# A change to a kernel

A Trainium2 kernel in raw Bass. Each change is traced through the code before it is run; then its result is given, and at the end why.

## The inputs

From the reference program:

~~~python
kernel_name = 'mk_audio_tower_d1_tok_aud1d768_r4_e2d1c7'
~~~

The reference program's inputs, by name, type and shape:

~~~text
x: float32 [64, 20000]
L0_tok_mel_filters: float32 [40, 51]
L0_tok_dct: float32 [13, 40]
L0_tok_w_proj: float32 [13, 192]
L0_tok_b_proj: float32 [192]
L0_attn_Wq: float32 [192, 192]
L0_attn_Wk: float32 [192, 192]
L0_attn_Wv: float32 [192, 192]
L0_attn_Wo: float32 [192, 192]
L0_attn_proj: float32 [64, 16]
L0_ffn_Wqk: float32 [192, 384]
L0_ffn_bqk: float32 [384]
L0_ffn_Wv: float32 [3, 192, 64]
L0_ffn_bv: float32 [3, 64]
L0_ffn_conv_w: float32 [64, 1, 3]
L0_ffn_conv_b: float32 [64]
L0_ffn_glob: float32 [4, 64]
L0_ffn_pos_bias: float32 [64, 64]
L0_ffn_Wg1: float32 [192, 32]
L0_ffn_bg1: float32 [32]
L0_ffn_Wg2: float32 [32, 3]
L0_ffn_bg2: float32 [3]
L0_ffn_Wp: float32 [192, 192]
L0_ffn_bp: float32 [192]
~~~

## The kernel

This version passes the check below. Parts that the changes do not touch are left out, as marked.

~~~python
import itertools
import concourse.bass as bass
from concourse import mybir
from contextlib import ExitStack
BATCH, AUDIO = 64, 20000
FRAME, STEP = 100, 160
S = 1 + (AUDIO - FRAME) // STEP
NFFT = FRAME // 2 + 1
NPOW = FRAME
NMEL, NMFCC, DIM = 40, 13, 192
NY = NMFCC + 1
NL = 3 * NMEL
KP = NL + 2
HW = DIM + NY
HEADS, DH, M = 12, 16, 64
HH = HEADS // 2
NE, HD = 3, 64
NH = 32
FW = 3 * DIM + NH
SP = S + 1
KT = DIM // 2
G = 4
NG = BATCH // G
LN_EPS = 1e-5
LOG_EPS = 1e-6
LN_1E4 = 9.210340371976184
NEG = -1e30
PAIRS = [(0, 0), (0, 1), (0, 2), (1, 0), (1, 1), (2, 0)]
KY = len(PAIRS) * NY
KB = 3 * HEADS
KZ = KY + KB
ZW = 2 * KZ
def audio_tower(nc, ins, out):
    fp32, bf16, f32r = mybir.dt.float32, mybir.dt.bfloat16, mybir.dt.float32r
    ALU, ACT, AX = mybir.AluOpType, mybir.ActivationFunctionType, mybir.AxisListType.X
    ctx = ExitStack()
    def sb(name, shape, dt=fp32):
        return ctx.enter_context(nc.sbuf_tensor(name, shape, dt))
    def sem(name):
        return ctx.enter_context(nc.semaphore(name))
    with ctx:
# ... lines 42 to 78 left out
        def tmp(name, shape, dt=fp32):
            return own.enter_context(nc.sbuf_tensor(name, shape, dt))
# ... lines 81 to 99 left out
        bank = [ctx.enter_context(nc.psum_tensor(f"bank{i}", [128, 512], fp32)) for i in range(8)]
# ... lines 101 to 123 left out
        def rep(x, lo, n):
            return a6[:, x, lo:lo + n]
# ... lines 126 to 131 left out
        NC = len(chunks)
# ... lines 133 to 135 left out
        def issue(eng, half):
            for n, (dst, src) in enumerate(loads):
                if n % 2 == half:
                    eng.dma_start(dst, src).then_inc(w_in if n < len(first) else w_later, 16)
        with nc.Block() as block:
            @block.sync
            def _(sp):
                issue(sp, 0)
                sp.wait_ge(heads_b, 1)
                sp.dma_start(w_ke[KY:KZ, :], headsb[:, :]).then_inc(heads_in, 16)
                sp.wait_ge(c_x2, NC)
                sp.dma_start(w_qe[0:KB, :], headsb[:, :]).then_inc(heads_in, 16)
            @block.scalar
            def _(act):
                issue(act, 1)
                for n in range(NC + 1):
                    if n < NC:
                        rows = chunks[n][2]
                        act.wait_ge(c_pe, n + 1)
                        if n >= 2:
                            act.wait_ge(c_x1, n - 1)
                        nc.scalar.activation(part[0][n % 2][0:rows, :], bank[4 + n % 4][0:rows, 0:HH * M], ACT.Copy)\
                            .then_inc(c_p0, 1)
                    if n > 0:
                        c = n - 1
                        rows = chunks[c][2]
                        act.wait_ge(c_x1, c + 1)
                        if c >= 2:
                            act.wait_ge(c_x2, c - 1)
                        nc.scalar.activation(part[1][c % 2][0:rows, :], rest[c % 2][0:rows, :], ACT.Copy).then_inc(c_p1, 1)
            @block.gpsimd
            def _(pool):
                nc.gpsimd.memset(a6[:, :, :], 0.0).then_inc(s_pool, 1)
                nc.gpsimd.memset(yk_all[:, :, :, :], 0.0).then_inc(s_pool, 1)
                pool.wait_ge(s_pool, 2)
                nc.gpsimd.memset(yk_all[:, :, 0, NY:NY + 1], 1.0)
                nc.gpsimd.memset(onesb[:, :], 1.0)
                nc.gpsimd.memset(ones[:, :], 1.0)
                nc.gpsimd.memset(log_eps[:, :], LOG_EPS)
                nc.gpsimd.memset(neg_half[:, :], -0.5)
                pool.wait_ge(w_in, 16 * len(first))
                nc.gpsimd.tensor_copy(headsb[:, :], heads[:, :]).then_inc(heads_b, 1)
            @block.tensor
            def _(pe):
                pe.wait_ge(w_in, 16 * len(first))
                nc.tensor.matmul(bank[0][0:KP, 0:DIM], dctx[:, :], wpb[:, :], start=True, stop=True)\
                    .then_inc(s_pe, 1)
                pe.wait_ge(s_dve, 1)
                for t in range(2):
                    last = nc.tensor.transpose(bank[1][0:KT, t * NY:(t + 1) * NY],
                                               wpc[:, t * KT:(t + 1) * KT], ident[0:NY, 0:NY])
                last.then_inc(s_pe, 1)
                pe.wait_ge(s_dve, 2)
                for n in range(6):
                    w = wv_a if n >= 4 else wqk_a
                    c = (n % 2 if n >= 4 else n) * KT
                    for t in range(2):
                        last = nc.tensor.matmul(bank[2][0:KT, n * NY:(n + 1) * NY], w[:, t, c:c + KT],
                                                wpcT[:, t, :], start=(t == 0), stop=(t == 1))
                last.then_inc(s_pe, 1)
                pe.wait_ge(s_dve, 3)
                for half in range(2):
                    last = nc.tensor.matmul(bank[3][0:HH * NY, half * DIM:(half + 1) * DIM], avT[:, half, :],
                                            wo_a[:, half, :], start=True, stop=True)
                last.then_inc(s_pe, 1)
                for n, (dst, cols, rows, later_rows, terms) in enumerate(chunks):
                    if n >= 4:
                        pe.wait_ge(c_x1, n - 3)
                    for t, (l, r) in enumerate(terms):
                        last = nc.tensor.matmul(bank[4 + n % 4][0:rows, 0:HH * M], l, r, start=(t == 0),
                                                stop=(t == len(terms) - 1))
                    last.then_inc(c_pe, 1)
            @block.vector
            def _(dve):
                link = Chain(dve, sem("setup_chain"))
                dve.wait_ge(w_in, 16 * len(first))
                link(nc.vector.reduce_sum(wrow[:, 0:1], wpb[:, :], AX))
                link(nc.vector.tensor_scalar(wrow[:, 1:2], wrow[:, 0:1], 1.0 / DIM, None, ALU.mult))
                link(nc.vector.tensor_scalar(wpc[:, :], wpb[:, :], wrow[:, 1:2], None, ALU.subtract))
                nc.vector.engine_nop().then_inc(s_dve, 1)
                dve.wait_ge(s_pe, 1)
                link(nc.vector.tensor_copy(pd[:, 0:DIM], bank[0][0:KP, 0:DIM]))
                dve.wait_ge(s_pe, 2)
                link(nc.vector.tensor_copy(wpcT[:, :, :], bank[1][0:KT, 0:2 * NY].rearrange("p (t n) -> p t n", t=2)))
                for t in range(2):
                    link(nc.vector.tensor_copy(
                        wpcT6[:, t, :].rearrange("p (r n) -> p r n", n=NY),
                        wpcT[:, t:t + 1, :].broadcast_to([KT, len(PAIRS), NY])))
                nc.vector.engine_nop().then_inc(s_dve, 1)
                dve.wait_ge(s_pe, 3)
                dve.wait_ge(s_pool, 2)
                for n in range(4):
                    src = bank[2][0:KT, n * NY:(n + 1) * NY].rearrange("p (r n) -> p r n", r=1)
                    link(nc.vector.tensor_scalar(
                        a6[:, n, KB:KB + KY].rearrange("p (r n) -> p r n", n=NY),
                        src.broadcast_to([KT, len(PAIRS), NY]), 0.5, None, ALU.mult))
                for n in range(2):
                    src = bank[2][0:KT, (4 + n) * NY:(5 + n) * NY].rearrange("p (r n) -> p r n", r=1)
                    link(nc.vector.tensor_tensor(
                        avT[:, n, :].rearrange("p (r n) -> p r n", n=NY),
                        src.broadcast_to([KT, HH, NY]), blk[:, :].rearrange("p (r n) -> p r n", n=NY), ALU.mult))
                nc.vector.engine_nop().then_inc(s_dve, 1)
                dve.wait_ge(s_pe, 4)
                link(nc.vector.tensor_copy(w_vo[:, :, :], bank[3][0:HH * NY, 0:2 * DIM].rearrange("p (t n) -> p t n", t=2)))
                nc.vector.engine_nop().then_inc(s_dve, 1)
                for n in range(NC + 1):
                    if n < NC:
                        rows, later_rows = chunks[n][2], chunks[n][3]
                        dve.wait_ge(c_p0, n + 1)
                        if n >= 2:
                            dve.wait_ge(c_x2, n - 1)
                        nc.vector.scalar_tensor_tensor(rest[n % 2][0:rows, :], part[0][n % 2][0:rows, :], later_rows[0:rows, 0:1],
                                                       bank[4 + n % 4][0:rows, 0:HH * M], ALU.mult, ALU.add).then_inc(c_x1, 1)
                    if n > 0:
                        dst, cols, rows, later_rows, _ = chunks[n - 1]
                        dve.wait_ge(c_p1, n)
                        nc.vector.scalar_tensor_tensor(dst[0:rows, cols], part[1][(n - 1) % 2][0:rows, :], later_rows[0:rows, 1:2],
                                                       rest[(n - 1) % 2][0:rows, :], ALU.mult, ALU.add).then_inc(c_x2, 1)
                dve.wait_ge(w_later, 16 * len(later))
                link(nc.vector.tensor_copy(pdh[:, :], pd[:, :]))
                nc.vector.scalar_tensor_tensor(pdr[:, :], pdh[:, :], less_e[:, 1:2], pd[:, :], ALU.mult, ALU.add)
                nc.vector.tensor_copy(identb[:, :], ident[:, :])
                nc.vector.tensor_copy(causalb[:, :, :],
                                      causal[:, :].rearrange("p (e s) -> p e s", e=1).broadcast_to([S, NE, S]))
# ... lines 260 to 264 left out
    def __init__(self, eng, done):
        self.eng, self.done, self.count = eng, done, 0
    def __call__(self, instruction):
        self.count += 1
        instruction.then_inc(self.done, 1)
        self.eng.wait_ge(self.done, self.count)
def pipeline(eng, step, items, unroll, skew, peel=0):
    first = -(-max(skew, peel) // unroll)
    for t in range(first * unroll):
        step(t, t % unroll, t // unroll)
    with eng.Fori(first, items // unroll) as i:
        for j in range(unroll):
            step(i * unroll + j, j, i)
    for t in range(items, items + skew):
        step(t, t % unroll, t // unroll)
def there(t, items):
    return not isinstance(t, int) or 0 <= t < items
def wait(eng, s, n):
    if not isinstance(n, int) or n > 0:
        eng.wait_ge(s, n)
COUNTS = itertools.count()
def wait_apart(eng, s, n, *others):
    if isinstance(n, int):
        for x in (*others, (s, n)):
            wait(eng, *x)
        return
    with eng.register(f"count{next(COUNTS)}") as r:
        eng.reg_add(r, n, 0)
        for x in others:
            wait(eng, *x)
        eng.wait_ge(s, 1)
        eng.wait_ge(s, r)
def with_exitstack_sb(phase):
    def run(nc, sem, *rest):
        with ExitStack() as own:
            phase(nc, lambda name, shape, dt=mybir.dt.float32: own.enter_context(nc.sbuf_tensor(name, shape, dt)),
                  sem, *rest)
    return run
@with_exitstack_sb
def tokens(nc, sb, sem, bank, ins, out, v):
    fp32, bf16, f32r = mybir.dt.float32, mybir.dt.bfloat16, mybir.dt.float32r
    ALU, ACT = mybir.AluOpType, mybir.ActivationFunctionType
# ... lines 307 to 312 left out
    T = G * S
# ... lines 314 to 323 left out
    yrest = sb("yrest", [S, G, NY])
    bp0, bp1 = sb("bp0", [3, DIM + NH], bf16), sb("bp1", [3, DIM + NH], bf16)
    brest = sb("brest", [3, DIM + NH])
    x_in = [sem(f"x_in{i}") for i in range(2)]
    p_xT, p_dft, p_mel, p_hy, p_ysT = (sem(n) for n in ("p_xT", "p_dft", "p_mel", "p_hy", "p_ysT"))
    a_xT, a_pow, a_log, a_h = (sem(n) for n in ("a_xT", "a_pow", "a_log", "a_h"))
    d_stat, d_y, d_ysT, d_var, d_aggr, d_log = (sem(n) for n in ("d_stat", "d_y", "d_ysT", "d_var", "d_aggr", "d_log"))
    g_rstd, g_yk = sem("g_rstd"), sem("g_yk")
    B_XT, B_DFT, B_MEL, B_HY, B_YST = bank[0], bank[1], bank[2], bank[3:5], bank[5]
    SKEW = 7
    frames = ins["x"].rearrange("b (f s) -> f b s", s=STEP)
    def gsl(t):
        return bass.ds(t * G, G)
    with nc.Block() as block:
        @block.sync
        def _(sp):
            def step(t, j, i):
                if there(t, NG):
                    wait(sp, p_xT, t - 1)
                    sp.dma_start(xg[j][:, :, :], frames[:, gsl(t), 0:FRAME]).then_inc(x_in[j], 16)
            pipeline(sp, step, NG, 2, 0, peel=2)
            sp.wait_ge(heads_in, 32)
        @block.tensor
        def _(pe):
            def step(t, j, i):
                if there(t, NG):
                    wait(pe, x_in[j], (t - j) * 8 + 16)
                    wait(pe, a_xT, t)
                    for b in range(G):
                        last = nc.tensor.transpose(B_XT[0:FRAME, b * S:(b + 1) * S], xg[j][:, b, :], ident[0:S, 0:S])
                    last.then_inc(p_xT, 1)
                if there(t - 1, NG):
                    wait(pe, a_xT, t)
                    wait(pe, a_pow, t - 1)
                    nc.tensor.matmul(B_DFT[0:NPOW, 0:T], dft[:, :], xT[1 - j][:, :], start=True, stop=True)\
                        .then_inc(p_dft, 1)
                if there(t - 2, NG):
                    wait(pe, a_pow, t - 1)
                    wait(pe, a_log, t - 2)
                    nc.tensor.matmul(B_MEL[0:NL, 0:T], mel2[:, :], power[j][:, :], start=True, stop=True)\
                        .then_inc(p_mel, 1)
                if there(t - 3, NG):
                    wait(pe, d_log, t - 2)
                    wait(pe, a_h, t - 3)
                    for b in range(G):
                        last = nc.tensor.matmul(B_HY[b // 2][0:S, (b % 2) * HW:(b % 2 + 1) * HW],
                                                logEp[1 - j][:, b, 0:S], pdr[:, :], start=True, stop=True)
                    last.then_inc(p_hy, 1)
                if there(t - 6, NG):
                    wait(pe, d_y, 5 * (t - 5))
                    wait(pe, d_ysT, t - 6)
                    for b in range(G):
                        last = nc.tensor.matmul(B_YST[0:KY, b * S:(b + 1) * S], zt_all[:, (t - 6) * G + b, KB:KB + KY],
                                                identb[0:S, 0:S], start=True, stop=True)
                    last.then_inc(p_ysT, 1)
            pipeline(pe, step, NG, 2, SKEW)
        @block.scalar
        def _(act):
            def step(t, j, i):
                if there(t, NG):
                    wait(act, p_xT, t + 1)
                    wait(act, p_dft, t - 1)
                    nc.scalar.activation(xT[j][:, :], B_XT[0:FRAME, 0:T], ACT.Copy).then_inc(a_xT, 1)
                if there(t - 1, NG):
                    wait(act, p_dft, t)
                    wait(act, p_mel, t - 2)
                    nc.scalar.activation(power[1 - j][:, :], B_DFT[0:NPOW, 0:T], ACT.Square).then_inc(a_pow, 1)
                if there(t - 2, NG):
                    wait(act, p_mel, t - 1)
                    wait(act, d_log, t - 3)
                    for x in (logE, logEh):
                        last = nc.scalar.activation(x[j][:, :, :], B_MEL[0:NL, 0:T].rearrange("p (b s) -> p b s", b=G), ACT.Ln,
                                                    bias=log_eps[0:NL, :])
                    last.then_inc(a_log, 1)
                if there(t - 3, NG):
                    wait(act, p_hy, t - 2)
                    for half in range(2):
                        last = nc.scalar.activation(
                            h_all[:, bass.ds((t - 3) * G + 2 * half, 2), :],
                            B_HY[half][0:S, 0:2 * HW].rearrange("p (b n) -> p b n", b=2), ACT.Copy)
                    last.then_inc(a_h, 1)
            pipeline(act, step, NG, 2, SKEW)
        @block.gpsimd
        def _(pool):
            def step(t, j, i):
                if there(t - 4, NG):
                    u = j
                    wait_apart(pool, d_var, t - 3)
                    nc.gpsimd.tensor_tensor(rstd[u][:, :], vare[u][:, :], neg_half[0:S, :], ALU.pow).then_inc(g_rstd, 1)
                if there(t - 6, NG):
                    z = zt_all[:, gsl(t - 6), KB:KB + KY].rearrange("p b (r n) -> p b r n", n=NY)
                    wait_apart(pool, d_y, 5 * (t - 5))
                    nc.gpsimd.tensor_copy(yk_all[:, gsl(t - 6), :, 0:NY], z[:, :, 1::2, :]).then_inc(g_yk, 1)
            pipeline(pool, step, NG, 2, SKEW)
        @block.vector
        def _(dve):
            def step(t, j, i):
                u = 1 - j
                if there(t - 3, NG):
                    wait(dve, a_log, t - 2)
                    wait(dve, p_hy, t - 4)
                    nc.vector.scalar_tensor_tensor(logEp[u][0:NL, :, 0:S], logEh[u][:, :, :], less_e[0:NL, 0:1],
                                                   logE[u][:, :, :], ALU.mult, ALU.add).then_inc(d_log, 1)
                v, c = t - 4, t - 5
                if there(c, NG):
                    y = y_all[:, gsl(c), :]
                    y4 = y_all[:, gsl(c), :].rearrange("p b (r n) -> p b r n", r=1)
                    r4 = yrest[:, :, :].rearrange("p b (r n) -> p b r n", r=1)
                    z = zt_all[:, gsl(c), KB:KB + KY].rearrange("p b (r n) -> p b r n", n=NY)
                def moments(b):
                    return nc.vector.bn_stats(stats[j][:, b, :], h_all[:, v * G + b, 0:DIM])
                if there(v, NG):
                    wait(dve, a_h, v + 1)
                    moments(0)
                if there(c, NG):
                    wait(dve, g_rstd, c + 1)
                    nc.vector.tensor_tensor(y, h_all[:, gsl(c), DIM:HW],
                                            rstd[1 - j][:, :].rearrange("p (b n) -> p b n", n=1).broadcast_to([S, G, NY]),
                                            ALU.mult).then_inc(d_y, 1)
                if there(v, NG):
                    moments(1)
                if there(c, NG):
                    wait(dve, d_y, 5 * c + 1)
                    nc.vector.tensor_copy(z[:, :, 0:3, :], y4.broadcast_to([S, G, 3, NY])).then_inc(d_y, 1)
                if there(v, NG):
                    moments(2)
                if there(c, NG):
                    wait(dve, d_y, 5 * c + 2)
                    nc.vector.tensor_tensor(yrest[:, :, :], y, z[:, :, 0, :], ALU.subtract).then_inc(d_y, 1)
                if there(v, NG):
                    moments(3).then_inc(d_stat, 1)
                if there(c, NG):
                    wait(dve, d_y, 5 * c + 3)
                    nc.vector.tensor_copy(z[:, :, 3:5, :], r4.broadcast_to([S, G, 2, NY])).then_inc(d_y, 1)
                if there(v, NG):
                    wait_apart(dve, d_stat, v + 1)
                    for b in range(G):
                        last = nc.vector.bn_aggr(mv[j][:, b, :], stats[j][:, b, :])
                    last.then_inc(d_aggr, 1)
                if there(c, NG):
                    wait(dve, d_y, 5 * c + 4)
                    nc.vector.tensor_tensor(z[:, :, 5, :], yrest[:, :, :], z[:, :, 3, :], ALU.subtract).then_inc(d_y, 1)
                if there(v, NG):
                    wait(dve, d_aggr, v + 1)
                    wait(dve, g_rstd, v - 1)
                    nc.vector.tensor_scalar(vare[j][:, :], mv[j][:, :, 1], LN_EPS, None, ALU.add).then_inc(d_var, 1)
                if there(t - 6, NG):
                    wait(dve, p_ysT, t - 5)
                    nc.vector.tensor_copy(ysT_all[:, gsl(t - 6), :],
                                          B_YST[0:KY, 0:T].rearrange("p (b n) -> p b n", b=G)).then_inc(d_ysT, 1)
            link = Chain(dve, sem("f_parts"))
            for i in range(2):
                link(nc.vector.tensor_copy(
                    logEp[i][:, :, :], ones[0:KP, 0:SP].rearrange("p (b s) -> p b s", b=1).broadcast_to([KP, G, SP])))
            link(nc.vector.tensor_copy(f_wh[:, :, :], f_w[:, :, :]))
            link(nc.vector.tensor_tensor(f_wl[:, :, :], f_w[:, :, :], f_wh[:, :, :], ALU.subtract))
            link(nc.vector.tensor_copy(bp0[:, :], f_bvg[:, :]))
            link(nc.vector.scalar_tensor_tensor(brest[:, :], bp0[:, :], less_b[:, 0:1], f_bvg[:, :], ALU.mult, ALU.add))
            link(nc.vector.tensor_copy(bp1[:, :], brest[:, :]))
            link(nc.vector.scalar_tensor_tensor(f_bparts[:, :], bp1[:, :], less_b[:, 1:2], brest[:, :], ALU.mult, ALU.add))
            pipeline(dve, step, NG, 2, SKEW)
@with_exitstack_sb
def attention(nc, sb, sem, bank, ins, out, v):
    fp32, bf16 = mybir.dt.float32, mybir.dt.bfloat16
    ALU, ACT, AX = mybir.AluOpType, mybir.ActivationFunctionType, mybir.AxisListType.X
    ident, identb, ones = v["ident"], v["identb"], v["ones"]
    w_raw, w_q0, w_qe, w_ke, w_vo = v["w_raw"], v["w_q0"], v["w_qe"], v["w_ke"], v["w_vo"]
    h_all, zt_all, ysT_all, yk_all, onesb, bd = (v[n] for n in ("h_all", "zt_all", "ysT_all", "yk_all", "onesb", "bd"))
    f16 = mybir.dt.float16
    HALF = HH * M
    R1 = NY + 1
    mx_all = sb("mx_all", [S, BATCH, 2 * HEADS])
    dg_all = sb("dg_all", [S, BATCH, 2 * HEADS])
    mxk = sb("mxk", [S, G * HEADS])
    stab = sb("stab", [G * HEADS, 1])
    stabd = sb("stabd", [G * HEADS, G * HEADS])
    off0 = sb("off0", [S, G, 2 * HEADS])
    off = sb("off", [S, G, 2, HEADS])
    orest = sb("orest", [S, G, 2, HEADS])
    sq = [sb(f"sq{i}", [S, 2 * DIM]) for i in range(2)]
    zT = [sb(f"zT{i}", [KZ, 2, S], bf16) for i in range(2)]
    kf = [sb(f"kf{i}", [S, HEADS * M]) for i in range(2)]
    kh = [sb(f"kh{i}", [S, HEADS * M], f16) for i in range(2)]
    kl = [sb(f"kl{i}", [S, HEADS * M], f16) for i in range(2)]
    qf = [sb(f"qf{i}", [128, HH, S]) for i in range(2)]
    qh = [sb(f"qh{i}", [128, HH, 128], f16) for i in range(4)]
    ql = [sb(f"ql{i}", [128, HH, 128], f16) for i in range(4)]
    csum = sb("csum", [128, HH * R1])
    cbd = [sb(f"cbd{i}", [128, HH, 2, R1]) for i in range(2)]
    crest = [sb(f"crest{i}", [128, HH, 2, R1]) for i in range(2)]
    cpart = [[sb(f"cpart{p}{i}", [128, HH, 2, R1], bf16) for p in range(3)] for i in range(4)]
    rden = [sb(f"rden{i}", [S, HEADS]) for i in range(2)]
    rn = [sb(f"rn{i}", [S, HEADS * NY]) for i in range(2)]
    rnT = [sb(f"rnT{i}", [HH * NY, 2, S]) for i in range(2)]
    names = ["raw", "dash", "mxT", "stab", "z", "ek", "eq", "ctx", "num", "numT", "proj"]
    p = {n: sem(f"p_{n}") for n in names}
    a = {n: sem(f"a_{n}") for n in ("sq", "ek", "eq", "z", "c1", "c2", "numT")}
    d = {n: sem(f"d_{n}") for n in ("dg", "max", "mxk", "stab", "off", "csum", "cbd", "crest", "ql", "rden", "num", "h")}
    g = {n: sem(f"g_{n}") for n in ("kl", "ql", "c3", "off", "zero")}
    B_RAW, B_M, B_X, B_T, B_C, B_R = bank[0], bank[1:3], bank[3:5], bank[5], bank[6], bank[7]
    QD = 3
    Z, KQ, CT, NU, TR, PR = 6, 7, 8, 10, 11, 12
    with nc.Block() as block:
        @block.tensor
        def _(pe):
            pe.wait_ge(g["zero"], 8)
            def dash(t, c):
                w = (w_q0, w_ke)[c // 2]
                wait(pe, d["max"], 4 * t + c - 1)
                nc.tensor.matmul(B_M[c % 2][0:S, 0:HALF], ysT_all[:, t, :], w[0:KY, (c % 2) * HALF:(c % 2 + 1) * HALF],
                                 start=True, stop=True).then_inc(p["dash"], 1)
            def step(t, j, i):
                if there(t, BATCH):
                    dash(t, 0)
                    dash(t, 1)
                    wait(pe, a["sq"], t)
                    wait(pe, d["h"], t - PR)
                    nc.tensor.matmul(B_RAW[0:S, 0:2 * DIM], ysT_all[:, t, :], w_raw[:, :], start=True, stop=True)\
                        .then_inc(p["raw"], 1)
                b = t - KQ
                if there(b, BATCH):
                    wait(pe, a["z"], b + 1)
                    for half in range(2):
                        wait(pe, a["eq"], 2 * b - 1 + half)
                        nc.tensor.matmul(B_X[half][0:S, 0:HALF], zT[(j - KQ) % 2][:, 1, :],
                                         w_ke[:, half * HALF:(half + 1) * HALF], start=True, stop=True)\
                            .then_inc(p["ek"], 1)
                b = t - Z
                if there(b, BATCH):
                    wait(pe, g["off"], b - (j - Z) % G + G)
                    wait(pe, a["z"], b)
                    if j == 0 and there(t - 4, BATCH):
                        wait(pe, d["stab"], 2 * i - 1)
                    if j == 1 and there(t - 5, BATCH):
                        wait(pe, d["off"], 3 * i)
                    for n, lo in enumerate((0, KB)):
                        last = nc.tensor.matmul(B_T[0:KZ, n * S:(n + 1) * S], zt_all[:, b, lo:lo + KZ], identb[0:S, 0:S],
                                                start=True, stop=True)
                    last.then_inc(p["z"], 1)
                if there(t, BATCH):
                    dash(t, 2)
                    dash(t, 3)
                b = t - CT
                if there(b, BATCH):
                    wait(pe, g["kl"], b + 1)
                    wait(pe, a["numT"], b - 3)
                    y = yk_all[:, bass.ds(b, 1), :, :].rearrange("p b r n -> p b (r n)")
                    nc.tensor.matmul(B_C[:, 0:HH * 3 * R1], onesb[0:S, :], y.broadcast_to([S, HH, 3 * R1]),
                                     start=True, stop=False, skip_group_check=True)
                    for n in range(HH):
                        for x in (kh, kl):
                            last = nc.tensor.matmul(B_C[:, n * 3 * R1:(n + 1) * 3 * R1],
                                                    x[(j - CT) % 2][:, n * 128:(n + 1) * 128], y[:, 0, :],
                                                    start=False, stop=(x is kl), skip_group_check=True)
                    last.then_inc(p["ctx"], 1)
                b = t - KQ
                if there(b, BATCH):
                    for half in range(2):
                        wait(pe, a["ek"], 2 * b + 1 + half)
                        for n in range(3):
                            f = (3 * half + n) * 128
                            last = nc.tensor.matmul(B_X[half][:, n * S:(n + 1) * S], w_qe[:, f:f + 128],
                                                    zT[(j - KQ) % 2][:, 0, :], start=True, stop=True)
                        last.then_inc(p["eq"], 1)
                b = t - NU
                if there(b, BATCH):
                    wait(pe, d["ql"], b + 1)
                    wait(pe, g["ql"], b + 1)
                    wait(pe, g["c3"], b + 1)
                    wait(pe, d["num"], b)
                    c = cpart[(j - NU) % 4]
                    for r in range(3):
                        nc.tensor.matmul(B_R[:, 0:HH * 2 * R1], onesb[:, :], c[r][:, :, :, :].rearrange("p n w r -> p (n w r)"),
                                         start=(r == 0), stop=False, skip_group_check=True)
                    for n in range(HH):
                        for x in (qh, ql):
                            for r in range(3):
                                last = nc.tensor.matmul(B_R[:, n * 2 * R1:(n + 1) * 2 * R1], x[(j - NU) % 4][:, n, :],
                                                        c[r][:, n, :, :].rearrange("p w r -> p (w r)"), start=False,
                                                        stop=(x is ql and r == 2), skip_group_check=True)
                    last.then_inc(p["num"], 1)
                b = t - TR
                if there(b, BATCH):
                    wait(pe, d["num"], b + 1)
                    if there(t - CT, BATCH):
                        wait(pe, d["csum"], t - CT + 1)
                    else:
                        wait(pe, a["numT"], b)
                    for n in range(2):
                        last = nc.tensor.transpose(B_C[0:HH * NY, n * S:(n + 1) * S],
                                                   rn[(j - TR) % 2][:, n * HH * NY:(n + 1) * HH * NY], ident[0:S, 0:S])
                    last.then_inc(p["numT"], 1)
                b = t - PR
                if there(b, BATCH):
                    wait(pe, a["numT"], b + 1)
                    wait(pe, a["sq"], t + 1 if there(t, BATCH) else BATCH)
                    wait(pe, d["h"], b)
                    for n in range(2):
                        last = nc.tensor.matmul(B_RAW[0:S, 0:DIM], rnT[(j - PR) % 2][:, n, :], w_vo[:, n, :],
                                                start=(n == 0), stop=(n == 1))
                    last.then_inc(p["proj"], 1)
                if j == 3 and there(t, BATCH):
                    if there(t - Z, BATCH):
                        wait(pe, a["z"], t - Z + 1)
                    wait_apart(pe, d["mxk"], i + 1)
                    nc.tensor.transpose(B_T[0:G * HEADS, 0:S], mxk[:, :], ident[0:S, 0:S]).then_inc(p["mxT"], 1)
                if j == 0 and there(t - 4, BATCH):
                    wait(pe, d["stab"], 2 * i)
                    if there(t - Z, BATCH):
                        wait(pe, a["z"], t - Z + 1)
                    nc.tensor.matmul(B_T[0:S, 0:G * HEADS], ones[0:G * HEADS, 0:S], stabd[:, :], start=True, stop=True)\
                        .then_inc(p["stab"], 1)
            pipeline(pe, step, BATCH, 4, PR, peel=PR + 1)
        @block.scalar
        def _(act):
            def step(t, j, i):
                if there(t, BATCH):
                    wait(act, p["raw"], t + 1)
                    wait(act, d["dg"], t - 1)
                    nc.scalar.activation(sq[j % 2][:, :], B_RAW[0:S, 0:2 * DIM], ACT.Square, scale=0.5).then_inc(a["sq"], 1)
                b = t - KQ
                if there(b, BATCH):
                    wait(act, p["ctx"], b - 1)
                    for half in range(2):
                        wait(act, p["ek"], 2 * b + 1 + half)
                        for x in (kf, kh):
                            last = nc.scalar.activation(x[(j - KQ) % 2][:, half * HALF:(half + 1) * HALF],
                                                        B_X[half][0:S, 0:HALF], ACT.Exp)
                        last.then_inc(a["ek"], 1)
                b = t - Z
                if there(b, BATCH):
                    wait(act, p["z"], b + 1)
                    wait(act, p["eq"], 2 * (b - 1))
                    nc.scalar.activation(zT[(j - Z) % 2][:, :, :], B_T[0:KZ, 0:2 * S].rearrange("p (n s) -> p n s", n=2),
                                         ACT.Copy).then_inc(a["z"], 1)
                b = t - KQ
                if there(b, BATCH):
                    wait(act, p["num"], b - 3)
                    wait(act, d["ql"], b - 1)
                    wait(act, g["ql"], b - 1)
                    for half in range(2):
                        wait(act, p["eq"], 2 * b + 1 + half)
                        for x in (qf[(j - KQ) % 2][:, 3 * half:3 * half + 3, :], qh[(j - KQ) % 4][:, 3 * half:3 * half + 3, 0:S]):
                            last = nc.scalar.activation(x, B_X[half][:, 0:3 * S].rearrange("p (n s) -> p n s", n=3), ACT.Exp)
                        last.then_inc(a["eq"], 1)
                for b, n, src, made, done in ((t - CT, 0, cbd, d["cbd"], a["c1"]), (t - CT - 1, 1, crest, d["crest"], a["c2"])):
                    if there(b, BATCH):
                        wait(act, made, b + 1)
                        wait(act, p["num"], b - 3)
                        nc.scalar.activation(cpart[(j - CT - n) % 4][n][:, :, :, :], src[(j - CT - n) % 2][:, :, :, :], ACT.Copy)\
                            .then_inc(done, 1)
                b = t - TR
                if there(b, BATCH):
                    wait(act, p["numT"], b + 1)
                    wait(act, p["proj"], b - 1)
                    nc.scalar.activation(rnT[(j - TR) % 2][:, :, :], B_C[0:HH * NY, 0:2 * S].rearrange("p (n s) -> p n s", n=2),
                                         ACT.Copy).then_inc(a["numT"], 1)
            pipeline(act, step, BATCH, 4, PR, peel=PR + 1)
        @block.vector
        def _(dve):
            def step(t, j, i):
                if j == 0 and there(t - 4, BATCH):
                    wait(dve, p["mxT"], i)
                    nc.vector.reduce_max(stab[:, :], B_T[0:G * HEADS, 0:S], AX).then_inc(d["stab"], 1)
                    wait(dve, d["stab"], 2 * i - 1)
                    nc.vector.tensor_scalar(stabd[:, :], ident[0:G * HEADS, 0:G * HEADS], stab[:, 0:1], None, ALU.mult)\
                        .then_inc(d["stab"], 1)
                if j == 1 and there(t - 5, BATCH):
                    grp = bass.ds(t - 5, G)
                    wait(dve, g["off"], t - 5)
                    nc.vector.tensor_scalar(off0[:, :, :], dg_all[:, grp, :], -0.5, LN_1E4, ALU.mult, ALU.add)\
                        .then_inc(d["off"], 1)
                    wait(dve, d["off"], 3 * i - 2)
                    nc.vector.tensor_tensor(off[:, :, 0, :], off0[:, :, 0:HEADS], mx_all[:, grp, 0:HEADS], ALU.subtract)\
                        .then_inc(d["off"], 1)
                    wait(dve, p["stab"], i)
                    nc.vector.tensor_tensor(off[:, :, 1, :], off0[:, :, HEADS:2 * HEADS],
                                            B_T[0:S, 0:G * HEADS].rearrange("p (b h) -> p b h", b=G), ALU.subtract)\
                        .then_inc(d["off"], 1)
                b = t - CT - 1
                if there(b, BATCH):
                    u = (j - CT - 1) % 2
                    wait(dve, g["c3"], b - 1)
                    wait(dve, a["c1"], b + 1)
                    nc.vector.tensor_tensor(crest[u][:, :, :, :], cbd[u][:, :, :, :], cpart[(j - CT - 1) % 4][0][:, :, :, :],
                                            ALU.subtract).then_inc(d["crest"], 1)
                if there(t, BATCH):
                    for c in range(4):
                        wait(dve, p["dash"], 4 * t + 1 + c)
                        nc.vector.reduce_max(mx_all[:, t, c * HH:(c + 1) * HH],
                                             B_M[c % 2][0:S, 0:HALF].rearrange("p (h m) -> p h m", m=M), AX)\
                            .then_inc(d["max"], 1)
                    wait(dve, a["sq"], t + 1)
                    nc.vector.reduce_sum(dg_all[:, t, :], sq[j % 2][:, :].rearrange("p (h d) -> p h d", d=DH), AX)\
                        .then_inc(d["dg"], 1)
                if j == 3 and there(t, BATCH):
                    wait_apart(dve, d["max"], 4 * t + 4)
                    wait(dve, p["mxT"], i)
                    nc.vector.tensor_copy(mxk[:, :].rearrange("p (b h) -> p b h", b=G),
                                          mx_all[:, bass.ds(t - 3, G), HEADS:2 * HEADS]).then_inc(d["mxk"], 1)
                b = t - CT
                if there(b, BATCH):
                    wait(dve, p["ctx"], b + 1)
# ... lines 727 to 730 left out
                    wait(dve, a["c1"], b - 1)
                    nc.vector.tensor_tensor(cbd[(j - CT) % 2][:, :, :, :],
                                            csum[:, :].rearrange("p (n w r) -> p n w r", n=HH, w=1).broadcast_to([128, HH, 2, R1]),
                                            bd[:, :].rearrange("p (n w r) -> p n w r", n=1, r=1).broadcast_to([128, HH, 2, R1]),
                                            ALU.mult).then_inc(d["cbd"], 1)
                b = t - NU
                if there(b, BATCH):
                    u = (j - NU) % 2
                    num = B_R[0:S, 0:HEADS * R1].rearrange("p (h r) -> p h r", h=HEADS)
                    wait(dve, p["num"], b + 1)
# ... lines 741 to 743 left out
                    nc.vector.tensor_tensor(rn[u][:, :].rearrange("p (h r) -> p h r", h=HEADS), num[:, :, 0:NY],
                                            rden[u][:, :].rearrange("p (h r) -> p h r", r=1).broadcast_to([S, HEADS, NY]),
                                            ALU.mult).then_inc(d["num"], 1)
                b = t - KQ
                if there(b, BATCH):
                    wait(dve, a["eq"], 2 * b + 2)
                    wait(dve, p["num"], b - 3)
                    nc.vector.tensor_tensor(ql[(j - KQ) % 4][:, 0:QD, 0:S], qf[(j - KQ) % 2][:, 0:QD, :],
                                            qh[(j - KQ) % 4][:, 0:QD, 0:S], ALU.subtract).then_inc(d["ql"], 1)
                b = t - PR
                if there(b, BATCH):
                    wait(dve, p["proj"], b + 1)
                    nc.vector.tensor_tensor(h_all[:, b, 0:DIM], B_RAW[0:S, 0:DIM], h_all[:, b, 0:DIM], ALU.add)\
                        .then_inc(d["h"], 1)
            pipeline(dve, step, BATCH, 4, PR, peel=PR + 1)
        @block.gpsimd
        def _(pool):
            for i in range(4):
                nc.gpsimd.memset(qh[i][:, :, S:128], 0.0).then_inc(g["zero"], 1)
                nc.gpsimd.memset(ql[i][:, :, S:128], 0.0).then_inc(g["zero"], 1)
            def step(t, j, i):
                b = t - CT - 2
                if there(b, BATCH):
                    wait_apart(pool, a["c2"], b + 1, (p["num"], b - 3))
                    nc.gpsimd.tensor_tensor(cpart[(j - CT - 2) % 4][2][:, :, :, :], crest[(j - CT) % 2][:, :, :, :],
                                            cpart[(j - CT - 2) % 4][1][:, :, :, :], ALU.subtract).then_inc(g["c3"], 1)
                if j == 1 and there(t - 5, BATCH):
                    c = t - 5
                    z = zt_all[:, bass.ds(c, G), :].rearrange("p b (w c) -> p b w c", w=2)
                    wait_apart(pool, d["off"], 3 * i)
                    nc.gpsimd.tensor_copy(z[:, :, :, 0:HEADS], off[:, :, :, :]).then_inc(g["off"], 1)
                    wait_apart(pool, g["off"], c + 1)
                    nc.gpsimd.tensor_tensor(orest[:, :, :, :], off[:, :, :, :], z[:, :, :, 0:HEADS], ALU.subtract)\
                        .then_inc(g["off"], 1)
                    wait_apart(pool, g["off"], c + 2)
                    nc.gpsimd.tensor_copy(z[:, :, :, HEADS:2 * HEADS], orest[:, :, :, :]).then_inc(g["off"], 1)
                    wait_apart(pool, g["off"], c + 3)
                    nc.gpsimd.tensor_tensor(z[:, :, :, 2 * HEADS:3 * HEADS], orest[:, :, :, :],
                                            z[:, :, :, HEADS:2 * HEADS], ALU.subtract).then_inc(g["off"], 1)
                b = t - KQ
                if there(b, BATCH):
                    wait_apart(pool, a["ek"], 2 * b + 2, (p["ctx"], b - 1))
                    nc.gpsimd.tensor_tensor(kl[(j - KQ) % 2][:, :], kf[(j - KQ) % 2][:, :], kh[(j - KQ) % 2][:, :],
                                            ALU.subtract).then_inc(g["kl"], 1)
                if there(b, BATCH):
                    wait_apart(pool, a["eq"], 2 * b + 2, (p["num"], b - 3))
                    nc.gpsimd.tensor_tensor(ql[(j - KQ) % 4][:, QD:HH, 0:S], qf[(j - KQ) % 2][:, QD:HH, :],
                                            qh[(j - KQ) % 4][:, QD:HH, 0:S], ALU.subtract).then_inc(g["ql"], 1)
            pipeline(pool, step, BATCH, 4, PR, peel=PR + 1)
@with_exitstack_sb
def ffn(nc, sb, sem, bank, ins, out, v):
    fp32, bf16 = mybir.dt.float32, mybir.dt.bfloat16
    ALU, ACT, AX = mybir.AluOpType, mybir.ActivationFunctionType, mybir.AxisListType.X
# ... lines 797 to 801 left out
    SCALE = HD ** -0.5
# ... lines 803 to 838 left out
    B_ZT, B_TILE, B_V, B_S, B_PT, B_MIX, B_OUT = bank[0], bank[1:3], bank[3], bank[4], bank[5], bank[6], bank[7]
    ZS, ZT, TL, VS, LG, CV, SC, PT, MX, MT, OT = 1, 2, 6, 6, 10, 7, 11, 12, 13, 14, 14
    N_SET = 22
    PASSES = [(0, f_wh, 0), (0, f_wl, 0), (2, f_wh, 0), (1, f_wh, 1), (1, f_wl, 1)]
    def zpart(n, u, s=slice(None)):
        return zTl[u][:, s] if n == 2 else zTh[u][:, n, s]
    def col(x):
        return x.rearrange("p (b n) -> p b n", n=1)
    with nc.Block() as block:
        @block.sync
        def _(sp):
            def step(t, j, i):
                b = t - OT
                if there(b, BATCH):
                    wait(sp, d["out"], b + 1)
                    sp.dma_start(out[b, :, :], h_all[:, b, 0:DIM]).then_inc(stored, 16)
            pipeline(sp, step, BATCH, 8, OT)
            sp.wait_ge(stored, 16 * BATCH)
# ... lines 857 to 1106 left out
        def _(pool):
            for i in range(8):
                nc.gpsimd.memset(vv[i][:, :, HD:V1], 1.0).then_inc(g["set"], 1)
            for i in range(2):
                nc.gpsimd.memset(q0[i][:, :, 0:1], 0.0).then_inc(g["set"], 1)
                nc.gpsimd.memset(q0[i][:, :, S + 1:S + 2], 0.0).then_inc(g["set"], 1)
                nc.gpsimd.memset(q0c[i][:, :, :], 0.0).then_inc(g["set"], 1)
                nc.gpsimd.memset(q1[i][:, :, :], 0.0).then_inc(g["set"], 1)
                nc.gpsimd.memset(k2[i][:, :, :], 0.0).then_inc(g["set"], 1)
                nc.gpsimd.memset(hid[i][:, :, NH:NH + 1], 1.0).then_inc(g["set"], 1)
            pool.wait_ge(g["set"], 20)
            for i in range(2):
                nc.gpsimd.memset(mixT[i][KT:KT + 1, :, :], 1.0).then_inc(g["set"], 1)
            pool.wait_ge(g["set"], N_SET)
            def step(t, j, i):
                b = t - LG
                if (j - LG) % 4 == 0 and there(b, BATCH):
                    c, u = groups(i, j, LG), (j - LG) % 8 // 4
                    wait_apart(pool, a["hid"], b + 4, (d["logit"], c))
                    nc.gpsimd.tensor_tensor(
                        gprod[:, :, :, :],
                        hid[u][:, :, :].rearrange("p b (e n) -> p b e n", e=1).broadcast_to([S, G, NE, NH + 1]),
                        f_wg2[:, :, :].rearrange("p (b e) n -> p b e n", b=1).broadcast_to([S, G, NE, NH + 1]),
                        ALU.mult).then_inc(g["prod"], 1)
                b = t
                if there(b, BATCH):
                    u = j % 2
                    wait(pool, d["z"], b - 1)
                    wait_apart(pool, d["var"], b + 1)
                    nc.gpsimd.tensor_tensor(rstd[u][:, :], vare[u][:, :], neg_half[0:S, 0:1], ALU.pow).then_inc(g["rstd"], 1)
                b = t - LG - 1
                if (j - LG - 1) % 4 == 0 and there(b, BATCH):
                    c = groups(i, j, LG + 1)
                    wait_apart(pool, d["lrec"], c + 1)
                    nc.gpsimd.tensor_tensor(gate[:, :, :], lexp[:, :, :], col(lrec[:, :]).broadcast_to([S, G, NE]), ALU.mult)\
                        .then_inc(g["gate"], 1)
                    wait_apart(pool, g["gate"], c + 1)
                    nc.gpsimd.tensor_tensor(gexp[:, :, :], gate[:, :, :], col(lrec[:, :]).broadcast_to([S, G, NE]), ALU.subtract)\
                        .then_inc(g["shift"], 1)
                    nc.gpsimd.tensor_tensor(less[:, :, 0:2], gate[:, :, 0:1].broadcast_to([S, G, 2]), gate[:, :, 1:3],
                                            ALU.subtract).then_inc(g["less"], 1)
                    nc.gpsimd.tensor_tensor(less[:, :, 2], gate[:, :, 1], gate[:, :, 2], ALU.subtract).then_inc(g["less"], 1)
                    wait_apart(pool, g["less"], 6 * c + 2)
                    nc.gpsimd.tensor_scalar(less[:, :, :], less[:, :, :], 0.0, None, ALU.is_lt).then_inc(g["less"], 1)
                    wait_apart(pool, g["less"], 6 * c + 3)
                    nc.gpsimd.tensor_tensor(drop[:, :, 0], less[:, :, 0], less[:, :, 1], ALU.mult).then_inc(g["less"], 1)
                    nc.gpsimd.tensor_tensor(both[:, :], less[:, :, 0], less[:, :, 2], ALU.mult).then_inc(g["less"], 1)
                    wait_apart(pool, g["less"], 6 * c + 5)
                    nc.gpsimd.tensor_tensor(drop[:, :, 1], less[:, :, 2], both[:, :], ALU.subtract).then_inc(g["less"], 1)
                b = t - LG - 2
                if (j - LG - 2) % 4 == 0 and there(b, BATCH):
                    c = groups(i, j, LG + 2)
                    wait_apart(pool, g["less"], 6 * c + 6)
                    wait_apart(pool, d["top"], c)
                    nc.gpsimd.tensor_scalar(keep[:, :, 0:2], drop[:, :, :], -1.0, 1.0, ALU.mult, ALU.add).then_inc(g["keep"], 1)
                    nc.gpsimd.tensor_tensor(keep[:, :, 2], drop[:, :, 0], drop[:, :, 1], ALU.add).then_inc(g["keep"], 1)
                    wait(pool, a["gexp"], c + 1)
                    wait_apart(pool, g["keep"], 2 * c + 2)
                    nc.gpsimd.tensor_tensor(keep[:, :, :], keep[:, :, :], gexp[:, :, :], ALU.mult).then_inc(g["kept"], 1)
            pipeline(pool, step, BATCH, 8, OT)
def groups(i, j, skew):
    return 2 * i + (j - skew) // 4
def kernel(**inputs):
# ... lines 1170 to 1179 left out
    heads = np.tile(np.arange(HEADS)[:, None] == np.arange(HEADS * M)[None, :] // M, (3, 1)).astype(f32)
# ... lines 1181 to 1205 left out
    arrays = {
        **consts,
        "x": x["x"], "mel2": np.tile(np.concatenate([mel.T, mel.T[1:NFFT - 1]]), (1, 3)), "dctx": dctx, "dctxT": dctx.T,
# ... lines 1209 to 1219 left out
    for name, a in arrays.items():
        a = np.ascontiguousarray(a)
        feed[f"in_{name}"] = a
        ins[name] = nc.dram_tensor(f"in_{name}", a.shape, mybir.dt.from_np(a.dtype), kind="ExternalInput").ap()
    out = nc.dram_tensor("out_0", (BATCH, S, DIM), mybir.dt.float32, kind="ExternalOutput").ap()
# ... lines 1225 to 1228 left out
~~~

## The check

Each version is built for the chip and then run in the instruction-level simulator with its race detector on. The run must end, and the outputs must be finite and agree with the reference within bounds. A version can fail by a data race, a semaphore race, a deadlock, NaN or inf, wrong values, a read of memory that it has not written, or a refusal by the build. The simulator fills memory that was never written with NaN and refuses most reads of bytes that still belong to an earlier tile. The race detector takes semaphore waits and drains, with what follows from them, as order. Queue order serves between TensorE's matmuls and transposes, except in the row-tile case below; on another engine it does not order a compute instruction's write after an earlier compute instruction's read, whatever the distance. It also counts as data races, when nothing orders them, two engines on one PSUM bank and 32-partition quadrant, reads included; two matmuls from different row tiles of one tiling mode into one bank and quadrant; and two Pool instructions in which different Q7 cores both read or both write the same 16 partitions, the cores being counted from each operand's start partition. A wait on an engine's compute instruction covers its earlier compute instructions. Most reads of SBUF or PSUM bytes last written under another tensor's name are refused, padding included.

## Change 1, to the kernel above

~~~diff
--- before.py
+++ after.py
@@ -522,7 +522,7 @@
     g = {n: sem(f"g_{n}") for n in ("kl", "ql", "c3", "off", "zero")}
     B_RAW, B_M, B_X, B_T, B_C, B_R = bank[0], bank[1:3], bank[3:5], bank[5], bank[6], bank[7]
     QD = 3
-    Z, KQ, CT, NU, TR, PR = 6, 7, 8, 10, 11, 12
+    Z, KQ, CT, NU, TR, PR = 6, 7, 8, 11, 12, 13
     with nc.Block() as block:
         @block.tensor
         def _(pe):
~~~

### Trace

1. The diff has one hunk, in `attention`: `Z, KQ, CT, NU, TR, PR = 6, 7, 8, 11, 12, 13`, formerly 10, 11, 12 for the last three. Z, KQ and CT stay. It moves by one step: the num matmuls (B_R, `cpart`, `qh`/`ql`), the transposes of `rn` into B_C with their copy to `rnT`, and the projection into B_RAW. Every `% 2` or `% 4` index using NU or TR or PR moves with it, as do PR waits and the `pipeline(..., PR, peel=PR + 1)` arguments. No buffer, bank or shape changes.

2. The pipeline frame. `first = -(-max(skew, peel) // unroll)` was ceil(13/4) = 4 and is ceil(14/4) = 4. Steps 0..15 stay unrolled with integer t, the loop runs i = 4..15, and the tail is t = 64..76. The tail needs batch 63 at t - PR = 63, t = 76, which is reached. Skew 13 fits below 16.

3. Slot indices. The slot for batch b at NU is `(j - NU) % 4`. At t = 11, j = 3: (3 - 11) % 4 = 0, batch 0. Writers: `cpart[(j - CT - n) % 4]` at t = 8, j = 0 gives 0; `qh[(j - KQ) % 4]` at t = 7, j = 3 gives 0. `rn[(j - TR) % 2]` at t = 12, j = 0 gives 0, matching `u = (j - NU) % 2` = 0 at t = 11. The slots agree.

4. Do four `qh`/`ql` slots still suffice? Slot 0 is rewritten for batch 4 at t = 11, after `wait(act, p["num"], b - 3)` = 1. The num matmuls of batch 0 now run in PE step 11 as well. Could that circle? In step 11 PE issues eq(4) after `wait(pe, a["ek"], 2 * b + 1 + half)`, and then num(0). Act signals ek before it waits for num. num(0) waits `d["ql"]` 1 and `g["ql"]` 1 (step 7), `g["c3"]` 1 (Pool step 10), and `d["num"]` 0. None depends on Act's eq(4), so the wait is met. The DVE and Pool `ql` writes carry the same count of p["num"]. No circle here.

5. `cpart`: batch 4 is written by Act at t = 12 after `wait(act, p["num"], b - 3)` = 1, and num(0) was issued in PE step 11. This closes.

6. B_C is shared by ctx and the transposes. In PE step t, ctx for batch t - 8 stands before the transposes for batch t - TR. ctx carries `wait(pe, a["numT"], b - 3)`. Which PE step supplies that count? a["numT"] is raised once per batch by Act's copy, after `wait(act, p["numT"], b + 1)`, and p["numT"] is raised by the transposes.
   - Old numbers, t = 12: ctx(4) waits a["numT"] >= 1, which is batch 0, transposed at t = 11, one step earlier.
   - New numbers, t = 12: ctx(4) waits a["numT"] >= 1. Batch 0 is transposed at t - 12 = 0, so t = 12, in the block after ctx in the same PE step.

7. Following that to the end: `wait` emits `eng.wait_ge` because b - 3 = 1 > 0. At t = 0..11 b is at most 3, so no wait is emitted, and no transpose is issued, since `there(t - TR, BATCH)` is false below t = 12. PE halts at the wait in step 12 with p["numT"] = 0. Act in step 12 reaches `wait(act, p["numT"], b + 1)` = 1 at the latest and stands there. a["numT"] has no other increment in the printed kernel, and PE's queue issues its instructions in program order past a wait, so the transposes cannot pass. PE and Act wait on each other for ever.

8. Does any other place fail earlier? Up to step 11, `wait(pe, d["h"], t - PR)` is not positive and no projection runs. The B_RAW reuse at `wait(pe, a["sq"], t + 1 ...)` keeps its form. B_R at num(0) has `d["num"]` 0, so no wait. DVE's num(0) at t = 11 waits p["num"] >= 1; lines 741 to 743 are left out, but they follow that wait. `wait(pe, d["csum"], t - CT + 1)` guards the transposes after ctx, and is never reached. No earlier unordered access appears.

9. Weighing: slots and the quadruple buffers hold. The ctx wait on a["numT"] needs an event queued behind itself on PE, on every schedule, with constants from the unrolled steps. The forecast is a hang in the attention phase at t = 12, before any output is stored.

Verdict before the run: it deadlocks (chance of passing: 2 in 100).

### Result

The version deadlocked.

~~~text
DeadlockException: Deadlock detected!
simulate(): machine quiescent with 41 timeline(s) still parked — deadlock:
  core 0 I-1774: parked on SemWait { wait: SyncWait { sync_type: semaphore, id: 151, ant_name: Some("a_numT"), wait_mode: sem_ge_imm, wait_value: Some(1), wait_reg: None }, receive_overhead_ns: 29 }
  core 0 I-1793: parked on DeviceAcq
~~~

## Trying a fix

Steps 6 and 7 found this: the message's "a_numT" SemWait for immediate 1 is ctx(4)'s wait at t = 12. Its distance 3 was the old `TR - CT`, now 4. The repair must count only copies of transposes issued in earlier PE steps.

~~~diff
--- before.py
+++ after.py
@@ -567,5 +567,5 @@
                 if there(b, BATCH):
                     wait(pe, g["kl"], b + 1)
-                    wait(pe, a["numT"], b - 3)
+                    wait(pe, a["numT"], b - (TR - CT))
                     y = yk_all[:, bass.ds(b, 1), :, :].rearrange("p b r n -> p b (r n)")
                     nc.tensor.matmul(B_C[:, 0:HH * 3 * R1], onesb[0:S, :], y.broadcast_to([S, HH, 3 * R1]),
~~~

The ctx for batch b now waits for b - 4 copies, exactly those of the transposes issued before it, so B_C stays protected and no wait points ahead. The risk is the tighter `p["num"]` waits: num(t - 11) now runs in the same step as the `qh`/`ql` writes that wait for it, yet needs only `c3` and `ql` of earlier steps. The left-out DVE lines likely keep their order. Chance of passing: 91 in 100.

The patched version passed the check.

The run confirms that `b - (TR - CT)` ends the deadlock without a race, though the patched version was not run on a chip. The patch cures the fault and keeps the whole change. "needs only `c3` and `ql` of earlier steps" is false: num also stands behind `wait(pe, d["num"], b)`, met by the previous step, and it is queued behind the eq matmuls of its own step, which wait for `a["ek"]` of that step. ScalarE signals that before it waits for `p["num"]`, so no circle forms. The forecast guessed at the left-out DVE lines; the pass fits that guess.

## Why change 1 failed

The rule comes from the code: a semaphore wait cannot be met by an instruction queued behind it on the same engine. Before the change the awaited transposes, those of batch b - 4, ran at step b + 7, one step ahead of ctx(b) at b + 8, so the literal 3 was right. A chip would hang too: the code's wait is never met, and the Trainium skill's page on debugging hangs lists unsatisfiable waits as a cause. Not run.

The trace in hindsight. Steps 6 and 7 decided it. One detail of step 7 is false: "Act in step 12 reaches `wait(act, p["numT"], b + 1)` = 1 at the latest and stands there". ScalarE stops earlier in step 12, in the KQ block for b = 5, at `wait(act, p["num"], b - 3)` = 2, because num(1) is also queued behind ctx(4). The cause is untouched, since TensorE waits on its own later instructions. The patched version passed with the slots and buffers that steps 3 to 5 had found sufficient.

To carry over. When a pipeline skew is lengthened, recompute for every wait whose count is a batch number less a constant the step at which the awaited batch is issued. Where the count rests on an instruction of the waiting engine itself, directly or through another engine, check that this instruction stands before the wait in that engine's program order; being in the same step is not enough.
